# A change to a kernel

A Trainium2 kernel in raw Bass for eight cores. Each change is traced through the code before it is run; then its result is given, and at the end why.

## The inputs

From the reference program:

~~~python
kernel_name = 'mk_flamingo_gated_d1_seqx_r2_fdb9d1'
~~~

The reference program's inputs, by name, type and shape, before any split over the cores:

~~~text
x: float32 [2, 1024, 2048]
ctx_4096: float32 [2, 2048, 2048]
g_xattn: float32 [1]
g_ffn: float32 [1]
L0_xattn_x1_scale: float32 [1]
L0_xattn_x1_zp: float32 [1]
L0_xattn_x2_scale: float32 [1]
L0_xattn_x2_zp: float32 [1]
L0_ffn_qweight: int32 [8, 2048, 64]
L0_ffn_lut4: float32 [2048, 16]
L0_ffn_lut8: float32 [2048, 256]
L0_ffn_bias: float32 [2048]
~~~

## The kernel

This version passes the check below. Parts that the changes do not touch are left out, as marked.

~~~python
import numpy as np
import concourse.bass as bass
from concourse import mybir
from contextlib import ExitStack
F32 = mybir.dt.float32
F16 = mybir.dt.float16
I32 = mybir.dt.int32
I16 = mybir.dt.int16
U8 = mybir.dt.uint8
ALU = mybir.AluOpType
ACT = mybir.ActivationFunctionType
AX = mybir.AxisListType
P = 128
CORES, B, S, D = 8, 2, 1024, 2048
TOK = 512
COLS = 1024
NT = TOK // P
KT = D // P
NC = 512
CH = D // NC
KP = 4
PIECES = KT // KP
OT = COLS // P
UNITS = 2 * OT
UI = D // 2
HALVES = 2 * NT
ROWS = 4
BANKS = 4
FILL = 4
WORDS = D // 32
LEVELS = 16
LEAVES = LEVELS // 2
SELECTS = LEAVES - 1
LAST = UNITS - 1
BATCHES = OT // 2
EPS = 1e-5
MID = 128.0
BIT0_AFTER = (1, 5, 9)
PAIRS = ((0, 1), (2, 3))
Q1_BANKS = (2, 3, 4, 5, 2, 5, 3, 5)
ORDER = ([(0, t) for t in range(NT)] + [(1, t) for t in range(NT)] + [(c, t) for pair in PAIRS for c in (2, 3) for t in pair])
ROWS_AFTER = {(5, 3): (0, 1), (5, 4): (2, 3), (6, 5): (4, 5), (6, 6): (6, 7)}
Y_BANKS = 2
AHEAD = 3
PAIRED = 4
TOP = 1024.0
TOP_WORD = float(np.array([0x64006400], np.int32).view(np.float32)[0])
QUAD = 32
FILL_AFTER = {9: 8, 12: 9, 15: 10, 18: 11, 20: 12, 24: 13, 26: 14, 28: 15}
SUBTRACT_AFTER = {8: 7} | {half + 1: m for half, m in FILL_AFTER.items() if m != UNITS - 1}
SQUARES = tuple((t, part) for pair in PAIRS for part in range(2) for t in pair)
X1_AFTER = {0: (0, 1), 2: (2, 3), 3: (4, 5), 5: (6, 7)}
X1_OUT_AFTER = {5: (0, 1), 6: (2, 3), 7: (4, 5), 8: (6, 7)}
EARLY = 12
Y_AFTER = {6: 0, 7: 1, 9: 2, 10: 3, 12: 4, 13: 5}
NSCALE = 1024.0
BITS = 0x01010101
LEAF_ORDER = ((0, 0), (1, 1), (3, 2), (2, 3), (5, 4), (7, 5), (6, 6), (4, 7))
def act_leaves(n):
    return (0, 3) if n >= 9 else (0,) if n == 0 else ()
def pool_leaves(n):
    return [i for i, _ in LEAF_ORDER if i not in act_leaves(n)]
def act_made(n, i):
    return sum(len(act_leaves(m)) for m in range(n)) + act_leaves(n)[::-1].index(i) + 1
def pool_made(n, i):
    return sum(len(pool_leaves(m)) for m in range(n)) + pool_leaves(n).index(i) + 1
class Count:
    def __init__(self):
        self.n = 0
    def tick(self):
        self.n += 1
        return self.n
def build(nc, x, ctx, par6, qplanes, lut4, bias, out):
    es = ExitStack()
    with es:
        def sb(name, shape, dt):
            return es.enter_context(nc.sbuf_tensor(name, shape, dt))
        def pb(name, shape, dt):
            return es.enter_context(nc.psum_tensor(name, shape, dt))
        def sem(name):
            return es.enter_context(nc.semaphore(name))
# ... lines 82 to 113 left out
        ident32 = sb("ident32", [P, P], F32)
        negative = sb("negative", [P, P], F16)
# ... lines 116 to 128 left out
        NEG_VAR, ROOT, HALF, GAIN = range(4)
        off = sb("off", [P, NT], F32)
        INV, ERR, RSTD, MEAN_R, SQ_EPS, SUM = range(6)
# ... lines 132 to 140 left out
        tp = pb("tp", [P, 2, NC], F32)
# ... lines 142 to 162 left out
        w_full, w_hi, w_rest, w_out = sem("w_full"), sem("w_hi"), sem("w_rest"), sem("w_out")
# ... lines 164 to 169 left out
        b0_ready, masks_made = sem("b0_ready"), sem("masks_made")
        act_leaf_made, pool_leaf_made, selected = sem("act_leaf_made"), sem("pool_leaf_made"), sem("selected")
        f_done, y_scaled, y_ready, y_last = sem("f_done"), sem("y_scaled"), sem("y_ready"), sem("y_last")
        out_done = [sem("out_done0"), sem("out_done1")]
        def select_parts(n):
            return (slice(0, UI // 2), slice(UI // 2, UI)) if n == LAST else (slice(0, UI),)
        def w_blocks(n, v, e):
            k = 8 * (n % 2)
            return wT(n // 2)[:, k + v.start:k + v.stop, e]
        def w_banks(v):
            return tp[:, :, :].rearrange("p v (k m) -> p (v k) m", m=P)[:, v]
        def first_leaf(n):
            return leaf[:, 0] if n % AHEAD == 0 else leaf0[:, n % AHEAD - 1]
        def wT(o):
            return wT_lower[:, o] if o < OT // 2 else wT_upper[:, o - OT // 2]
        def nth(c, t):
            return ORDER.index((c, t)) + 1
        def bank(c, t):
            return acc[:, t] if c < 2 else acc[:, 2 * (c - 2) + t % 2]
        def q1_bank(n):
            v = Q1_BANKS[n]
            return acc_half[:, v] if v < BANKS else tp_half[:, v - BANKS]
        def n_banks(n):
            pair = tp[:, :, :] if n % 2 else acc[:, 2 * (n // ROWS):2 * (n // ROWS) + 2]
            return pair.rearrange("p v (s m) -> p (v s) m", m=P)
        def row_slot(n):
            return rown[:, n % 2 if n < ROWS else n % ROWS]
        def n_part(n, e, s=slice(0, 8)):
            t, u = n // 2, n % 2
            return nT[:, :, e, t * P:(t + 1) * P].rearrange("p (s u) m -> p u s m", u=2)[:, u, s]
        def b0_bytes(n):
            o, h = n // 2, n % 2
            v = b0[:, (o // 2) % 2, o % 2, 4 * h:4 * h + 4].rearrange("p s w -> p (s w)")
            return v.bitcast(U8)
        block = es.enter_context(nc.Block())
        @block.sync
        def _(sp):
            sp.dma_start(par[:, :], par6.partition_broadcast(P)).then_inc(par_in, 16)
            sp.dma_start(lut[:, :, :], lut4.rearrange("(t p) v -> p t v", p=P)).then_inc(lut_in, 16)
            def load_planes(g):
                sp.dma_start(qw[:, g % 2].rearrange("p t b w -> p t (b w)"), q_v[:, 2 * g:2 * g + 2]).then_inc(qw_in[g % 2], 16)
            def load_ctx(c, j):
                if c:
                    sp.wait_ge(ctx_scaled, PIECES * (c - 1) + j + 1)
                sp.dma_start(ctx_st[:, j], ctx_v[:, j * KP:(j + 1) * KP, c * NC:(c + 1) * NC]).then_inc(ctx_in[j], 16)
            load_planes(0)
            for t in range(NT):
                sp.dma_start(xs[:, t], x_v[t]).then_inc(x_in[t], 16)
                if t == 1:
                    load_ctx(0, 0)
            for j in range(1, PIECES):
                load_ctx(0, j)
            sp.dma_start(bia[:, :], bias.rearrange("(t p) -> p t", p=P), allow_slow_non_contiguous=True).then_inc(bias_in, 16)
            load_planes(1)
            for c in range(1, CH):
                for j in range(PIECES):
                    load_ctx(c, j)
            for g in range(2, BATCHES):
                sp.wait_ge(masks_made, 4 * (g - 1))
                sp.wait_ge(b0_ready, g - 1)
                load_planes(g)
            for o in range(OT):
                if o < len(Y_AFTER):
                    sp.wait_ge(y_ready, o + 1)
                else:
                    sp.wait_ge(y_last, o - len(Y_AFTER) + 1)
                sp.dma_start(out[o * P:(o + 1) * P, :], o_st[:, o % 2]).then_inc(out_done[o % 2], 16)
            for s in range(2):
                sp.wait_ge(out_done[s], 16 * (OT // 2))
        @block.gpsimd
        def _(pool):
            G = nc.gpsimd
            pool.memset(byte_bits[:, 0:1], BITS).then_inc(bits_set, 1)
            pool.memset(top[:, :], TOP_WORD).then_inc(top_ready, 1)
            for s in (2, 3):
                pool.memset(top_slots[:, s], TOP_WORD).then_inc(rows_topped, 1)
            pool.memset(ones[:, :], 1.0).then_inc(ones_ready, 1)
            pool.memset(ident[:, :], 0.0).then_inc(ident_zero, 1)
            pool.memset(ident32[:, :], 0.0).then_inc(ident_zero, 1)
            pool.memset(negative[:, :], 0.0).then_inc(ident_zero, 1)
            pool.wait_ge(ident_zero, 3)
            for eye, one in ((ident, 1.0), (ident32, 1.0), (negative, -1.0)):
                pool.affine_select(out=eye[:, :], in_=eye[:, :], compare_op=ALU.not_equal, fill=one, base=0,
                                   pattern=[[-1, P]], channel_multiplier=1).then_inc(ident_ready, 1)
            def leaf_made(n, i):
                freed = dict(LEAF_ORDER)[i]
                if i == 0:
                    if n >= AHEAD:
                        pool.wait_ge(w_full, 2 * (n - AHEAD) + 2)
                elif n:
                    pool.wait_ge(selected, SELECTS * (n - 1) + freed)
                G.tensor_scalar(leaf[:, i] if i else first_leaf(n), b0_bytes(n), lutd[:, n // 2, i:i + 1],
                                lut[:, n // 2, 2 * i:2 * i + 1], ALU.mult, ALU.add).then_inc(pool_leaf_made, 1)
            def leaves(n):
                pool.wait_ge(b0_ready, n // 4 + 1)
                for a, i in enumerate(pool_leaves(n)):
                    leaf_made(n, i)
                    if (n, a) == (1, 0):
                        scale(NT - 1)
                    for m in ROWS_AFTER.get((n, a), ()):
                        n_rows(m)
            def scale(t):
                pool.wait_ge(ln_ready, 3)
                for h in range(2):
                    v = slice(h * UI, (h + 1) * UI)
                    if h:
                        pool.wait_ge(row_clipped, h)
                    G.tensor_scalar(rounded, xs[:, t, v], lq[:, 0, t:t + 1], lq[:, 1, t:t + 1], ALU.mult, ALU.add).then_inc(row_rounded, 1)
                    pool.wait_ge(row_rounded, h + 1)
                    G.tensor_scalar(rowq_bytes[:, t, v, 0], rounded, 255.0, 0.0, ALU.min, ALU.max).then_inc(row_clipped, 1)
            def n_rows(n):
                t, u = n // 2, n % 2
                pool.wait_ge(ln_ready, 4 + t // 2)
                if n < ROWS:
                    pool.wait_ge(a_done, nth(CH - 1, 1))
                    if n >= 2:
                        pool.wait_ge(n_full, n - 1)
                else:
                    pool.wait_ge(a_done, len(ORDER))
                    pool.wait_ge(n_full, ROWS)
                G.tensor_scalar(row_slot(n), xs[:, t, u * UI:(u + 1) * UI], lnx[:, 0, t:t + 1], lnx[:, 1, t:t + 1],
                                ALU.mult, ALU.add).then_inc(n_scaled, 1)
            def out_add(o):
                pool.wait_ge(y_scaled, o + 1)
                pool.wait_ge(x1_out, o + 1)
                G.tensor_tensor(o_st[:, o % 2], o_st[:, o % 2], x1T[:, o // 2, o % 2], ALU.add).then_inc(y_ready, 1)
            def zero_points():
                pool.wait_ge(der_ready, 1)
                pool.wait_ge(ones_ready, 1)
                G.tensor_scalar(c1m[:, 0], ones[:, 0:P], der[:, C1:C1 + 1], 0.0, ALU.mult, ALU.add).then_inc(cm_hi, 1)
                G.tensor_scalar(cz[:, :], ones[:, :], der[:, CZP:CZP + 1], 0.0, ALU.mult, ALU.add).then_inc(cz_ready, 1)
                pool.wait_ge(cm_hi, 1)
                G.tensor_scalar(c1m[:, 1], c1m[:, 0], -1.0, der[:, C1:C1 + 1], ALU.mult, ALU.add).then_inc(cm_ready, 1)
            pool.wait_ge(lut_ready, 1)
            leaves(0)
            zero_points()
            for n in range(1, UNITS):
                if n - 3 in Y_AFTER:
                    out_add(Y_AFTER[n - 3])
                leaves(n)
            out_add(Y_AFTER[LAST - 2])
        @block.scalar
        def _(act):
            A = nc.scalar
            def root(n, t):
                act.wait_ge(var_ready, n if n < 4 else 2 * n - 3)
                A.activation(ln[:, ROOT, t], ln[:, NEG_VAR, t], ACT.Sqrt, scale=-1.0).then_inc(root_ready, 1)
            def leaves(n):
                if n >= UNITS:
                    return
                act.wait_ge(b0_ready, n // 4 + 1)
                for i in act_leaves(n)[::-1]:
                    if i == 0 and n >= AHEAD:
                        act.wait_ge(w_full, 2 * (n - AHEAD) + 2)
                    if i:
                        act.wait_ge(selected, SELECTS * (n - 1) + dict(LEAF_ORDER)[i])
                    A.activation(first_leaf(n) if i == 0 else leaf[:, i], b0_bytes(n), ACT.Identity,
                                 bias=lut[:, n // 2, 2 * i:2 * i + 1], scale=lutd[:, n // 2, i:i + 1]).then_inc(act_leaf_made, 1)
            def top_slot(s):
                act.wait_ge(top_ready, 1)
                A.activation(top_slots[:, s], top[:, 0:1].broadcast_to([P, 2048]), ACT.Copy).then_inc(slots_topped, 1)
            def scale(t):
                if t == 0:
                    act.wait_ge(rows_topped, 2)
                act.wait_ge(ln_ready, min(t, 2) + 1)
                A.activation(rowq_bytes[:, t, :, 0], xs[:, t], ACT.Relu, bias=lq[:, 1, t:t + 1],
                             scale=lq[:, 0, t:t + 1]).then_inc(row_scaled, 1)
            def q1_copy(n):
                t, h = n // 2, n % 2
                act.wait_ge(q1_full, n + 1)
                A.activation(q1T[:, t, 8 * h:8 * h + 8].rearrange("p k m -> p (k m)"), q1_bank(n), ACT.Copy,
                             bias=-(MID + TOP)).then_inc(q1_out, 1)
            def r_high():
                act.wait_ge(r_full, 2)
                A.activation(r_hl[:, :], tp[:, 0], ACT.Identity, bias=der[:, KC1:KC1 + 1]).then_inc(r_hi, 1)
            def r_low():
                act.wait_ge(r_rest, 1)
                low = slice(2 * QUAD, P)
                A.activation(r_hl[low, :], tp[low, 0], ACT.Identity, bias=der[low, KC1:KC1 + 1]).then_inc(r_lo, 1)
            def ctx_scale(c, j):
                act.wait_ge(ctx_in[j], 16 * (c + 1))
                if c == 0:
                    act.wait_ge(slots_topped, 2)
                if c == 1:
                    act.wait_ge(q1_full, HALVES)
                if c >= 2:
                    act.wait_ge(a_done, NT * (c - 1))
                A.activation(q2_bytes[:, c % 2, j * KP:(j + 1) * KP, :, 0], ctx_st[:, j], ACT.Relu, bias=par[:, Z2:Z2 + 1],
                             scale=der[:, RS2:RS2 + 1]).then_inc(ctx_scaled, 1)
            def x1_square(t, part):
                act.wait_ge(shift_ready, 3)
                act.wait_ge(x1_added, nth(CH - 1 if part else CH - 2, t))
                v = slice((CH - 1) * NC, D) if part else slice(0, (CH - 1) * NC)
                if t or part:
                    act.wait_ge(x1_squared, SQUARES.index((t, part)))
                A.activation(unread[:, v], xs[:, t, v], ACT.Square, bias=shift[:, t:t + 1],
                             accum_out=squares[:, part, t:t + 1]).then_inc(x1_squared, 1)
            def w_high(n, v=slice(0, 8)):
                act.wait_ge(w_full, 2 * n + v.stop // 4)
                A.activation(w_blocks(n, v, 0), w_banks(v), ACT.Copy).then_inc(w_hi, (v.stop - v.start) // 4)
            def w_low(n, v=slice(0, 8)):
                act.wait_ge(w_rest, 2 * n + v.stop // 4)
                A.activation(w_blocks(n, v, 1), w_banks(v), ACT.Copy).then_inc(w_out, (v.stop - v.start) // 4)
            def unit_step(n):
                if PAIRED + 1 < n <= EARLY:
                    w_low(n - 1)
                w_high(n)
                if n >= EARLY:
                    w_low(n)
                leaves(n + 2)
                for o in X1_OUT_AFTER.get(n, ()):
                    x1_copy(o)
                if n in Y_AFTER:
                    y_scale(Y_AFTER[n])
            def y_scale(o):
                act.wait_ge(f_done, o + 1)
                if o >= 2:
                    act.wait_ge(out_done[o % 2], 16 * (o // 2))
                A.activation(o_st[:, o % 2], acc[:, o % Y_BANKS], ACT.Copy, scale=ro[:, 0, o:o + 1]).then_inc(y_scaled, 1)
            def x1_copy(o):
                act.wait_ge(x1_full, o + 1)
                A.activation(x1T[:, o // 2, o % 2], acc[:, Y_BANKS + o % 2], ACT.Identity, bias=ro[:, 1, o:o + 1]).then_inc(x1_out, 1)
            def n_high(n):
                act.wait_ge(n_full, n + 1)
                A.activation(n_part(n, 0), n_banks(n), ACT.Copy).then_inc(n_hi, 1)
            def n_low(n):
                act.wait_ge(n_rest, n + 1)
                A.activation(n_part(n, 1), n_banks(n), ACT.Copy).then_inc(n_lo, 1)
            top_slot(0)
            act.wait_ge(par_in, 16)
            A.activation(der[:, TX:TX + 2], par[:, 4:6], ACT.Tanh).then_inc(tanh_ready, 1)
            top_slot(1)
            act.wait_ge(lut_ready, 1)
            leaves(0)
            root(1, slice(0, 1))
# ... lines 405 to 449 left out
            x1_square(3, 0)
            n_high(0)
            n_high(1)
            n_low(0)
            n_low(1)
            n_high(2)
            n_high(3)
            n_low(2)
            n_low(3)
            x1_square(2, 1)
            x1_square(3, 1)
            root(5, slice(2, 4))
            w_high(4)
            w_low(4)
            n_high(4)
            n_high(5)
            n_low(4)
            n_low(5)
            n_high(6)
            n_high(7)
            n_low(6)
            n_low(7)
            act.wait_ge(bias_in, 16)
            for n in range(PAIRED + 1, LAST - 1):
                unit_step(n)
            w_high(LAST - 1)
            w_low(LAST - 1)
            for v in (slice(0, 4), slice(4, 8)):
                w_high(LAST, v)
                w_low(LAST, v)
        @block.vector
        def _(dve):
            V = nc.vector
            own = Count()
            def after(v):
                dve.wait_ge(dve_done, v)
            def step(inst):
                inst.then_inc(dve_done, 1)
                return own.tick()
            def col(i):
                return der[:, i:i + 1]
            dve.wait_ge(bits_set, 1)
            for n in range(8):
                a = step(V.tensor_scalar(bit_of[:, n:n + 1], byte_bits[:, 0:1], n, None, ALU.logical_shift_left))
            after(a)
            dve.wait_ge(par_in, 16)
# ... lines 496 to 504 left out
            after(a)
            V.tensor_scalar(flag[:, :], col(CC1), 0.0, None, ALU.is_gt).then_inc(flag_ready, 1)
            for q in range(4):
                rows = slice(q * QUAD, (q + 1) * QUAD)
# ... lines 509 to 528 left out
            def tanh_used():
                dve.wait_ge(tanh_ready, 1)
                after(step(V.tensor_scalar(col(TFN), col(TF), 1.0 / NSCALE, None, ALU.mult)))
                a = step(V.tensor_scalar(ro[:, 0], rmax[:, 3], col(TFN), None, ALU.mult))
                after(a)
                V.tensor_tensor(col(ALPHA), col(SS), col(TX), ALU.mult).then_inc(der_ready, 1)
# ... lines 535 to 547 left out
            def unit(n):
                o, h = n // 2, n % 2
                if n:
                    dve.wait_ge(selected, SELECTS * n)
                words = qw[:, (o // 2) % 2, o % 2:o % 2 + 1, 1:4].rearrange("p a b w -> p b a w").broadcast_to([P, 3, 4, WORDS])
                bits = bit_of[:, 4 * h:4 * h + 4].rearrange("p (a s c) -> p a s c", a=1, c=1).broadcast_to([P, 3, 4, WORDS])
                V.tensor_tensor(mk_words[:, :, :, :], words, bits, ALU.bitwise_and).then_inc(masks_made, 1)
                dve.wait_ge(masks_made, n + 1)
                yield
                L = [first_leaf(n), *(leaf[:, i] for i in range(1, LEAVES))]
                for v, part in enumerate(select_parts(n)):
                    yield from tree(n, L, part, SELECTS * (n + v))
            def tree(n, L, part, before):
                def made(i):
                    if i in act_leaves(n):
                        dve.wait_ge(act_leaf_made, act_made(n, i))
                    else:
                        dve.wait_ge(pool_leaf_made, pool_made(n, i))
                def choose(dst, bit, src, fresh=(), results=0):
                    for i in fresh:
                        made(i)
                    if results:
                        dve.wait_ge(selected, before + results)
                    V.copy_predicated(L[dst][:, part], mk_bytes[:, bit - 1, part], L[src][:, part]).then_inc(selected, 1)
                choose(0, 1, 1, fresh=(0, 1))
                yield
                choose(2, 1, 3, fresh=(2, 3))
                yield
                choose(0, 2, 2, results=2)
                yield
                choose(4, 1, 5, fresh=(4, 5))
                yield
                choose(6, 1, 7, fresh=(6, 7))
                yield
                choose(4, 2, 6, results=5)
                yield
                choose(0, 3, 4, results=6)
                yield
            def some(steps):
                for _ in range(steps):
                    next(selects)
            def units():
                for n in range(UNITS):
                    yield from unit(n)
                    if n in BIT0_AFTER:
                        bit0(1 + BIT0_AFTER.index(n))
            def x_stats(t):
                dve.wait_ge(x_in[t], 16)
                for j in range(4):
                    a = step(V.bn_stats(st1[:, t, j], xs[:, t, j * NC:(j + 1) * NC]))
                after(a)
                step(V.bn_aggr(mv1[:, t], st1[:, t].rearrange("p a n -> p (a n)")))
            def root_of(n, t, between=lambda: None):
                between()
                dve.wait_ge(root_ready, n)
                after(step(V.reciprocal(lnp[:, INV, t], ln[:, ROOT, t])))
                after(step(V.tensor_tensor(ln[:, HALF, t], ln[:, NEG_VAR, t], lnp[:, INV, t], ALU.mult)))
                after(step(V.tensor_tensor(lnp[:, ERR, t], ln[:, HALF, t], lnp[:, INV, t], ALU.mult)))
                after(step(V.tensor_scalar(ln[:, GAIN, t], lnp[:, ERR, t], 0.5, 1.5, ALU.mult, ALU.add)))
                after(step(V.tensor_tensor(lnp[:, RSTD, t], ln[:, GAIN, t], lnp[:, INV, t], ALU.mult)))
            def normal_q1(n, t, between=lambda: None):
                after(own.n)
                V.tensor_scalar(ln[:, NEG_VAR, t], mv1[:, t, 1], -1.0, -EPS, ALU.mult, ALU.add).then_inc(var_ready, 1)
                V.tensor_scalar(shift[:, t], mv1[:, t, 0], -1.0, None, ALU.mult).then_inc(shift_ready, 1)
                dve.wait_ge(shift_ready, n)
                root_of(n, t, between)
                step(V.tensor_scalar(lq[:, 0, t], lnp[:, RSTD, t], col(RS1), None, ALU.mult))
                after(step(V.tensor_tensor(lnp[:, MEAN_R, t], shift[:, t], lnp[:, RSTD, t], ALU.mult)))
                V.tensor_scalar(lq[:, 1, t], lnp[:, MEAN_R, t], col(RS1), par[:, Z1:Z1 + 1], ALU.mult, ALU.add).then_inc(ln_ready, 1)
            def x1_add(c, t):
                dve.wait_ge(a_done, nth(c, t))
                v = xs[:, t, c * NC:(c + 1) * NC]
                V.scalar_tensor_tensor(v, bank(c, t), col(ALPHA), v, ALU.mult, ALU.add,
                                       accum_out=sums[:, t, c:c + 1]).then_inc(x1_added, 1)
            def x1_chunk(c, tiles=range(NT)):
                for t in tiles:
                    x1_add(c, t)
            def mean_n(pair):
                t = slice(pair[0], pair[-1] + 1)
                dve.wait_ge(x1_added, nth(CH - 1, pair[-1]))
                after(step(V.tensor_reduce(lnp[:, SUM, t], sums[:, t, :], AX.X, ALU.add)))
                step(V.tensor_scalar(mean2[:, t], lnp[:, SUM, t], 1.0 / D, None, ALU.mult))
                step(V.scalar_tensor_tensor(off[:, t], lnp[:, SUM, t], 1.0 / D, shift[:, t], ALU.mult, ALU.add))
                dve.wait_ge(x1_squared, SQUARES.index((pair[-1], 0)) + 1)
                step(V.tensor_scalar(square_rest[:, t], squares[:, 0, t], 1.0 / D, EPS, ALU.mult, ALU.add))
            def normal_n(n, pair, between):
                t = slice(pair[0], pair[-1] + 1)
                dve.wait_ge(x1_squared, SQUARES.index((pair[-1], 1)) + 1)
                after(own.n)
                after(step(V.scalar_tensor_tensor(lnp[:, SQ_EPS, t], squares[:, 1, t], 1.0 / D, square_rest[:, t], ALU.mult, ALU.add)))
                for m in pair:
                    V.scalar_tensor_tensor(ln[:, NEG_VAR, m:m + 1], off[:, m:m + 1], off[:, m:m + 1], lnp[:, SQ_EPS, m:m + 1],
                                           ALU.mult, ALU.subtract).then_inc(var_ready, 1)
                dve.wait_ge(var_ready, 2 * n - 3)
                root_of(n, t, between)
                step(V.tensor_scalar(lnx[:, 0, t], lnp[:, RSTD, t], NSCALE, None, ALU.mult))
                after(step(V.tensor_tensor(lnp[:, MEAN_R, t], mean2[:, t], lnp[:, RSTD, t], ALU.mult)))
                V.tensor_scalar(lnx[:, 1, t], lnp[:, MEAN_R, t], -NSCALE, None, ALU.mult).then_inc(ln_ready, 1)
            selects = units()
            bit0(0)
# ... lines 648 to 660 left out
            dve.wait_ge(bias_in, 16)
            step(V.tensor_scalar(ro[:, 1], bia[:, :], col(TF), None, ALU.mult))
            some(5)
            x1_chunk(1, PAIRS[1])
            some(4)
            x1_chunk(2, PAIRS[0])
            some(8)
            x1_chunk(3, PAIRS[0])
            mean_n(PAIRS[0])
            some(1)
            normal_n(4, PAIRS[0], lambda: some(1))
            x1_chunk(2, PAIRS[1])
            some(6)
            x1_chunk(3, PAIRS[1])
            mean_n(PAIRS[1])
            some(3)
            normal_n(5, PAIRS[1], lambda: some(1))
            for _ in selects:
                pass
            for o in range(len(Y_AFTER), OT):
                dve.wait_ge(f_done, o + 1)
                dve.wait_ge(x1_out, o + 1)
                dve.wait_ge(out_done[o % 2], 16 * (o // 2))
                V.scalar_tensor_tensor(o_st[:, o % 2], acc[:, o % Y_BANKS], ro[:, 0, o:o + 1], x1T[:, o // 2, o % 2],
                                       ALU.mult, ALU.add).then_inc(y_last, 1)
        @block.tensor
        def _(pe):
            T = nc.tensor
            def q1_fill(n):
                if n < HALVES - 2:
                    pe.wait_ge(row_scaled, n // 2 + 1)
                else:
                    pe.wait_ge(row_clipped, n - HALVES + 3)
                if n >= 4:
                    pe.wait_ge(q1_out, n - 1 - Q1_BANKS[n - 1::-1].index(Q1_BANKS[n]) + 1)
                for k in range(KT // 2):
                    last = T.transpose(q1_bank(n)[:, k * P:(k + 1) * P], rowq[:, n, k * P:(k + 1) * P], ident[:, :])
                last.then_inc(q1_full, 1)
            def row_sums(pair):
                pe.wait_ge(q1_out, 2 * pair[-1] + 2)
                m = slice(pair[0] * P, (pair[-1] + 1) * P)
                for k in range(KT):
                    last = T.matmul(tp[:, 0, m], ones[:, 0:P], q1T[:, pair[0]:pair[-1] + 1, k], start=k == 0 and pair[0] == 0,
                                    stop=k == KT - 1, skip_group_check=True)
                last.then_inc(r_full, 1)
            def r_subtract():
                pe.wait_ge(r_hi, 1)
                T.matmul(tp[:, 0], negative[:, :], r_hl[:, :], start=False, stop=True, skip_group_check=True).then_inc(r_rest, 1)
            def w_fill(n, halves=range(2)):
                for v in halves:
                    pe.wait_ge(selected, SELECTS * (n + 1 + (v if n == LAST else 0)))
                    if n == 0:
                        pe.wait_ge(r_lo, 1)
                    elif n == PAIRED:
                        pe.wait_ge(n_lo, 4)
                    elif n == PAIRED + 1:
                        pe.wait_ge(n_lo, 8)
                    if n:
                        pe.wait_ge(w_out, 2 * (n - 1) + v + 1)
                    for k in range(4):
                        last = T.matmul(tp[:, v, k * P:(k + 1) * P], first_leaf(n)[:, (4 * v + k) * P:(4 * v + k + 1) * P],
                                        ident32[:, :], start=k == 0, stop=True, is_transpose=True, skip_group_check=True)
                    last.then_inc(w_full, 1)
            def w_subtract(n, halves=range(2)):
                for v in halves:
                    pe.wait_ge(w_hi, 2 * n + (v + 1 if n == LAST else 2))
                    T.matmul(tp[:, v].rearrange("p (k m) -> p k m", m=P), negative[:, :], w_blocks(n, slice(4 * v, 4 * v + 4), 0),
                             start=False, stop=True, skip_group_check=True).then_inc(w_rest, 1)
            def n_fill(n):
                pe.wait_ge(n_scaled, n + 1)
                if n == 1:
                    pe.wait_ge(w_out, 2 * PAIRED)
                elif n == 5:
                    pe.wait_ge(w_out, 2 * PAIRED + 2)
                elif n % ROWS == 0:
                    pe.wait_ge(x1_added, nth(2 + n // ROWS, 3))
                else:
                    pe.wait_ge(n_lo, n - 1)
                rows = row_slot(n).rearrange("p (t s) -> p s t", s=8)
                for i in range(2 * FILL):
                    last = T.matmul(n_banks(n)[:, i], rows[:, i], ident32[:, :], start=i % FILL == 0, stop=True,
                                    is_transpose=True, skip_group_check=True)
                last.then_inc(n_full, 1)
            def n_subtract(n):
                pe.wait_ge(n_hi, n + 1)
                for v in range(2):
                    part = slice(FILL * v, FILL * v + FILL)
                    last = T.matmul(n_banks(n)[:, part], negative[:, :], n_part(n, 0, part), start=False, stop=True, skip_group_check=True)
                last.then_inc(n_rest, 1)
            def x1_fill(o):
                side = acc[:, Y_BANKS + o % 2]
                if o >= 2:
                    pe.wait_ge(x1_out, o - 1)
                for t in range(NT):
                    last = T.transpose(side[:, t * P:(t + 1) * P], xs[:, t, o * P:(o + 1) * P], ident32[:, :])
                last.then_inc(x1_full, 1)
            def off_middle(c, tiles):
                for t in tiles:
                    for e in range(2):
                        for k in range(KT):
                            T.matmul(bank(c, t), c1m[:, e], q2[:, c % 2, k], start=False, stop=False)
            def x1_piece(c, j, tiles):
                pe.wait_ge(ctx_scaled, PIECES * c + j + 1)
                if j == 0:
                    if c == 1:
                        pe.wait_ge(x1_added, nth(0, tiles[-1]))
                    elif c and tiles[0] == 0:
                        pe.wait_ge(x1_added, nth(1, 1 + 2 * (c - 2)))
                    elif c:
                        pe.wait_ge(x1_added, nth(c, 1))
                if j == PIECES - 1:
                    if c == 0 and tiles[0] == 0:
                        pe.wait_ge(cm_ready, 1)
                        pe.wait_ge(cz_ready, 1)
                        pe.wait_ge(r_lo, 1)
                    with pe.If(off_mid > 0):
                        off_middle(c, tiles)
                    pe.end_ifs()
                for t in tiles:
                    if c == 0:
                        pe.wait_ge(q1_out, 2 * t + j // 2 + 1)
                    if j == PIECES - 1:
                        T.matmul(bank(c, t), r_hl[:, t * P:(t + 1) * P], cz[:, :], start=False, stop=False)
                    for k in range(j * KP, (j + 1) * KP):
                        last = T.matmul(bank(c, t), q1T[:, t, k], q2[:, c % 2, k], start=k == 0, stop=k == KT - 1)
                    if j == PIECES - 1:
                        last.then_inc(a_done, 1)
            def ffn_pair(n, pair):
                o, h = n // 2, n % 2
                m = slice(pair[0] * P, (pair[-1] + 1) * P)
                pe.wait_ge(n_lo, 4 if pair[0] == 0 else 8)
                pe.wait_ge(w_out, 2 * n + 2)
                for k in range(8 * h, 8 * h + 8):
                    w = wT(o)[:, k]
                    T.matmul(acc[:, o, m], w[:, 0], nT[:, k, 0, m], start=k == 0, stop=False)
                    T.matmul(acc[:, o, m], w[:, 0], nT[:, k, 1, m], start=False, stop=False)
                    last = T.matmul(acc[:, o, m], w[:, 1], nT[:, k, 0, m], start=False, stop=k == KT - 1)
                if h == 1 and pair[0]:
                    last.then_inc(f_done, 1)
            def ffn(n):
                o, h = n // 2, n % 2
                dst = acc[:, o % Y_BANKS]
                if h == 0 and o >= Y_BANKS:
                    pe.wait_ge(y_scaled, o - Y_BANKS + 1)
                for v in range(2):
                    pe.wait_ge(w_out, 2 * n + v + 1)
                    for k in range(8 * h + 4 * v, 8 * h + 4 * v + 4):
                        w = wT(o)[:, k]
                        T.matmul(dst, w[:, 0], nT[:, k, 0], start=k == 0, stop=False)
                        T.matmul(dst, w[:, 0], nT[:, k, 1], start=False, stop=False)
                        last = T.matmul(dst, w[:, 1], nT[:, k, 0], start=False, stop=k == KT - 1)
                        if n == LAST - 1 and v == 1 and k == 8 * h + 5:
                            w_subtract(LAST, (0,))
                        if 2 * n + v in SUBTRACT_AFTER and k == 8 * h + 4 * v + 1:
                            w_subtract(SUBTRACT_AFTER[2 * n + v])
                        if n == LAST and v == 0 and k == 8 * h + 1:
                            w_fill(LAST, (1,))
                    if h == 1 and v == 1:
                        last.then_inc(f_done, 1)
                    if n == LAST and v == 0:
                        w_subtract(LAST, (1,))
                    if 2 * n + v in FILL_AFTER:
                        m = FILL_AFTER[2 * n + v]
                        w_fill(m, (0,) if m == LAST else range(2))
            pe.wait_ge(ident_ready, 3)
            pe.wait_ge(flag_ready, 1)
            off_mid = pe.value_load(flag[0:1, 0:1], min_val=0, max_val=1)
            p0, p1 = PAIRS
            for n in range(4):
                q1_fill(n)
            x1_piece(0, 0, p0)
            row_sums(p0)
            q1_fill(4)
            q1_fill(5)
            q1_fill(6)
            x1_piece(0, 1, p0)
            q1_fill(7)
            x1_piece(0, 0, p1)
            x1_piece(0, 1, p1)
            row_sums(p1)
# ... lines 841 to 862 left out
            x1_piece(2, 0, p1)
            x1_piece(2, 1, p1)
            x1_piece(3, 2, p0)
            x1_piece(3, 3, p0)
            w_subtract(2)
            x1_piece(2, 2, p1)
            x1_piece(2, 3, p1)
            w_fill(3)
            x1_piece(3, 0, p1)
            w_subtract(3)
            x1_piece(3, 1, p1)
            n_fill(0)
            x1_piece(3, 2, p1)
            n_fill(1)
            n_subtract(0)
            x1_piece(3, 3, p1)
            n_fill(2)
            n_subtract(1)
            n_fill(3)
            n_subtract(2)
            n_subtract(3)
            ffn_pair(0, p0)
            w_fill(4)
            ffn_pair(1, p0)
            w_subtract(4)
            ffn_pair(2, p0)
            n_fill(4)
            ffn_pair(3, p0)
            n_fill(5)
            n_subtract(4)
            n_fill(6)
            n_subtract(5)
            n_fill(7)
            n_subtract(6)
            n_subtract(7)
            for n in range(PAIRED):
                ffn_pair(n, p1)
                if n % 2 == 0:
                    w_fill(5 + n // 2)
                else:
                    w_subtract(5 + n // 2)
                for o in X1_AFTER.get(n, ()):
                    x1_fill(o)
            w_fill(7)
            for n in range(PAIRED, UNITS):
                ffn(n)
                for o in X1_AFTER.get(n, ()):
                    x1_fill(o)
def declare_and_build(nc):
    def given(name, shape, dt=F32):
        return nc.dram_tensor(name, shape, dt, kind="ExternalInput").ap()
    x = given("x", (TOK, D))
    ctx = given("ctx", (D, D))
    par6 = given("par6", (6,))
    planes = given("planes", (COLS, 4, WORDS), I32)
    lut4 = given("lut4", (COLS, LEVELS))
    bias = given("bias", (COLS,))
    out = nc.dram_tensor("out", (COLS, TOK), F32, kind="ExternalOutput").ap()
    build(nc, x, ctx, par6, planes, lut4, bias, out)
# ... lines 922 to 934 left out
        def own_first(a, axis):
            return np.roll(a, -h * (a.shape[axis] // 2), axis)
# ... lines 937 to 951 left out
~~~

## The check

Each version is built for the chip and then run in the instruction-level simulator with its race detector on. The run must end, and the outputs must be finite and agree with the reference within bounds. A version can fail by a data race, a semaphore race, a deadlock, NaN or inf, wrong values, a read of memory that it has not written, or a refusal by the build. The simulator fills memory that was never written with NaN and refuses most reads of bytes that still belong to an earlier tile.

## Change 1, to the kernel above

~~~diff
--- before.py
+++ after.py
@@ -33,6 +33,9 @@
 SELECTS = LEAVES - 1
 LAST = UNITS - 1
 BATCHES = OT // 2
+HALF_UNITS = (slice(0, 4), slice(4, 8))
+LAST_PARTS = (slice(0, 4), slice(4, 6), slice(6, 8))
+LAST_SELECTS = {4: 0, 6: SELECTS, 8: SELECTS + 1}
 EPS = 1e-5
 MID = 128.0
 BIT0_AFTER = (1, 5, 9)
@@ -46,11 +49,11 @@
 TOP = 1024.0
 TOP_WORD = float(np.array([0x64006400], np.int32).view(np.float32)[0])
 QUAD = 32
-FILL_AFTER = {9: 8, 12: 9, 15: 10, 18: 11, 20: 12, 24: 13, 26: 14, 28: 15}
-SUBTRACT_AFTER = {8: 7} | {half + 1: m for half, m in FILL_AFTER.items() if m != UNITS - 1}
+FILL_AFTER = {8: 8, 12: 9, 15: 10, 18: 11, 22: 12, 24: 13, 26: 14, 28: 15}
+SUBTRACT_AFTER = {half + 1: m for half, m in FILL_AFTER.items() if m != UNITS - 1}
 SQUARES = tuple((t, part) for pair in PAIRS for part in range(2) for t in pair)
-X1_AFTER = {0: (0, 1), 2: (2, 3), 3: (4, 5), 5: (6, 7)}
-X1_OUT_AFTER = {5: (0, 1), 6: (2, 3), 7: (4, 5), 8: (6, 7)}
+X1_AFTER = {5: (6, 7)}
+X1_OUT_AFTER = {8: (6, 7)}
 EARLY = 12
 Y_AFTER = {6: 0, 7: 1, 9: 2, 10: 3, 12: 4, 13: 5}
 NSCALE = 1024.0
@@ -177,6 +180,8 @@
             k = 8 * (n % 2)
             return wT(n // 2)[:, k + v.start:k + v.stop, e]
         def w_banks(v):
+            if v == LAST_PARTS[2]:
+                v = slice(0, 2)
             return tp[:, :, :].rearrange("p v (k m) -> p (v k) m", m=P)[:, v]
         def first_leaf(n):
             return leaf[:, 0] if n % AHEAD == 0 else leaf0[:, n % AHEAD - 1]
@@ -255,7 +260,7 @@
                 freed = dict(LEAF_ORDER)[i]
                 if i == 0:
                     if n >= AHEAD:
-                        pool.wait_ge(w_full, 2 * (n - AHEAD) + 2)
+                        pool.wait_ge(w_full, 4 * (n - AHEAD) + 4)
                 elif n:
                     pool.wait_ge(selected, SELECTS * (n - 1) + freed)
                 G.tensor_scalar(leaf[:, i] if i else first_leaf(n), b0_bytes(n), lutd[:, n // 2, i:i + 1],
@@ -320,7 +325,7 @@
                 act.wait_ge(b0_ready, n // 4 + 1)
                 for i in act_leaves(n)[::-1]:
                     if i == 0 and n >= AHEAD:
-                        act.wait_ge(w_full, 2 * (n - AHEAD) + 2)
+                        act.wait_ge(w_full, 4 * (n - AHEAD) + 4)
                     if i:
                         act.wait_ge(selected, SELECTS * (n - 1) + dict(LEAF_ORDER)[i])
                     A.activation(first_leaf(n) if i == 0 else leaf[:, i], b0_bytes(n), ACT.Identity,
@@ -365,13 +370,13 @@
                 A.activation(unread[:, v], xs[:, t, v], ACT.Square, bias=shift[:, t:t + 1],
                              accum_out=squares[:, part, t:t + 1]).then_inc(x1_squared, 1)
             def w_high(n, v=slice(0, 8)):
-                act.wait_ge(w_full, 2 * n + v.stop // 4)
-                A.activation(w_blocks(n, v, 0), w_banks(v), ACT.Copy).then_inc(w_hi, (v.stop - v.start) // 4)
+                act.wait_ge(w_full, 4 * n + v.stop // 2)
+                A.activation(w_blocks(n, v, 0), w_banks(v), ACT.Copy).then_inc(w_hi, (v.stop - v.start) // 2)
             def w_low(n, v=slice(0, 8)):
-                act.wait_ge(w_rest, 2 * n + v.stop // 4)
-                A.activation(w_blocks(n, v, 1), w_banks(v), ACT.Copy).then_inc(w_out, (v.stop - v.start) // 4)
+                act.wait_ge(w_rest, 4 * n + v.stop // 2)
+                A.activation(w_blocks(n, v, 1), w_banks(v), ACT.Copy).then_inc(w_out, (v.stop - v.start) // 2)
             def unit_step(n):
-                if PAIRED + 1 < n <= EARLY:
+                if 2 * PAIRED < n <= EARLY:
                     w_low(n - 1)
                 w_high(n)
                 if n >= EARLY:
@@ -462,21 +467,39 @@
             w_high(4)
             w_low(4)
             n_high(4)
+            w_high(5)
+            w_low(5)
+            n_low(4)
             n_high(5)
-            n_low(4)
+            n_high(6)
             n_low(5)
-            n_high(6)
+            n_low(6)
             n_high(7)
-            n_low(6)
             n_low(7)
             act.wait_ge(bias_in, 16)
-            for n in range(PAIRED + 1, LAST - 1):
+            w_high(6)
+            w_low(6)
+            x1_copy(0)
+            x1_copy(1)
+            y_scale(0)
+            w_high(7)
+            leaves(9)
+            w_low(7)
+            x1_copy(2)
+            x1_copy(3)
+            y_scale(1)
+            x1_copy(4)
+            x1_copy(5)
+            for n in range(2 * PAIRED, LAST - 1):
                 unit_step(n)
             w_high(LAST - 1)
             w_low(LAST - 1)
-            for v in (slice(0, 4), slice(4, 8)):
-                w_high(LAST, v)
-                w_low(LAST, v)
+            w_high(LAST, LAST_PARTS[0])
+            w_low(LAST, LAST_PARTS[0])
+            w_high(LAST, LAST_PARTS[1])
+            w_high(LAST, LAST_PARTS[2])
+            w_low(LAST, LAST_PARTS[1])
+            w_low(LAST, LAST_PARTS[2])
         @block.vector
         def _(dve):
             V = nc.vector
@@ -563,7 +586,7 @@
                         dve.wait_ge(act_leaf_made, act_made(n, i))
                     else:
                         dve.wait_ge(pool_leaf_made, pool_made(n, i))
-                def choose(dst, bit, src, fresh=(), results=0):
+                def choose(dst, bit, src, fresh=(), results=0, part=part):
                     for i in fresh:
                         made(i)
                     if results:
@@ -581,7 +604,12 @@
                 yield
                 choose(4, 2, 6, results=5)
                 yield
-                choose(0, 3, 4, results=6)
+                if n == LAST and part.start:
+                    middle = (part.start + part.stop) // 2
+                    choose(0, 3, 4, results=6, part=slice(part.start, middle))
+                    choose(0, 3, 4, results=6, part=slice(middle, part.stop))
+                else:
+                    choose(0, 3, 4, results=6)
                 yield
             def some(steps):
                 for _ in range(steps):
@@ -673,8 +701,8 @@
             some(6)
             x1_chunk(3, PAIRS[1])
             mean_n(PAIRS[1])
-            some(3)
-            normal_n(5, PAIRS[1], lambda: some(1))
+            some(5)
+            normal_n(5, PAIRS[1], lambda: None)
             for _ in selects:
                 pass
             for o in range(len(Y_AFTER), OT):
@@ -706,32 +734,32 @@
             def r_subtract():
                 pe.wait_ge(r_hi, 1)
                 T.matmul(tp[:, 0], negative[:, :], r_hl[:, :], start=False, stop=True, skip_group_check=True).then_inc(r_rest, 1)
-            def w_fill(n, halves=range(2)):
-                for v in halves:
-                    pe.wait_ge(selected, SELECTS * (n + 1 + (v if n == LAST else 0)))
+            def w_fill(n, parts=HALF_UNITS):
+                for v in parts:
+                    pe.wait_ge(selected, SELECTS * (n + 1) + (LAST_SELECTS[v.stop] if n == LAST else 0))
                     if n == 0:
                         pe.wait_ge(r_lo, 1)
                     elif n == PAIRED:
                         pe.wait_ge(n_lo, 4)
-                    elif n == PAIRED + 1:
+                    elif n == PAIRED + 2:
                         pe.wait_ge(n_lo, 8)
                     if n:
-                        pe.wait_ge(w_out, 2 * (n - 1) + v + 1)
-                    for k in range(4):
-                        last = T.matmul(tp[:, v, k * P:(k + 1) * P], first_leaf(n)[:, (4 * v + k) * P:(4 * v + k + 1) * P],
-                                        ident32[:, :], start=k == 0, stop=True, is_transpose=True, skip_group_check=True)
-                    last.then_inc(w_full, 1)
-            def w_subtract(n, halves=range(2)):
-                for v in halves:
-                    pe.wait_ge(w_hi, 2 * n + (v + 1 if n == LAST else 2))
-                    T.matmul(tp[:, v].rearrange("p (k m) -> p k m", m=P), negative[:, :], w_blocks(n, slice(4 * v, 4 * v + 4), 0),
-                             start=False, stop=True, skip_group_check=True).then_inc(w_rest, 1)
+                        pe.wait_ge(w_out, 4 * n + 2 if v == LAST_PARTS[2] else 4 * (n - 1) + (v.stop + 3) // 4 * 2)
+                    for i, k in enumerate(range(v.start, v.stop)):
+                        last = T.matmul(w_banks(v)[:, i], first_leaf(n)[:, k * P:(k + 1) * P],
+                                        ident32[:, :], start=i == 0, stop=True, is_transpose=True, skip_group_check=True)
+                    last.then_inc(w_full, (v.stop - v.start) // 2)
+            def w_subtract(n, parts=HALF_UNITS):
+                for v in parts:
+                    pe.wait_ge(w_hi, 4 * n + (v.stop // 2 if n == LAST else 4))
+                    T.matmul(w_banks(v), negative[:, :], w_blocks(n, v, 0),
+                             start=False, stop=True, skip_group_check=True).then_inc(w_rest, (v.stop - v.start) // 2)
             def n_fill(n):
                 pe.wait_ge(n_scaled, n + 1)
                 if n == 1:
-                    pe.wait_ge(w_out, 2 * PAIRED)
+                    pe.wait_ge(w_out, 4 * PAIRED)
                 elif n == 5:
-                    pe.wait_ge(w_out, 2 * PAIRED + 2)
+                    pe.wait_ge(w_out, 4 * PAIRED + 8)
                 elif n % ROWS == 0:
                     pe.wait_ge(x1_added, nth(2 + n // ROWS, 3))
                 else:
@@ -789,7 +817,7 @@
                 o, h = n // 2, n % 2
                 m = slice(pair[0] * P, (pair[-1] + 1) * P)
                 pe.wait_ge(n_lo, 4 if pair[0] == 0 else 8)
-                pe.wait_ge(w_out, 2 * n + 2)
+                pe.wait_ge(w_out, 4 * n + 4)
                 for k in range(8 * h, 8 * h + 8):
                     w = wT(o)[:, k]
                     T.matmul(acc[:, o, m], w[:, 0], nT[:, k, 0, m], start=k == 0, stop=False)
@@ -803,25 +831,28 @@
                 if h == 0 and o >= Y_BANKS:
                     pe.wait_ge(y_scaled, o - Y_BANKS + 1)
                 for v in range(2):
-                    pe.wait_ge(w_out, 2 * n + v + 1)
+                    pe.wait_ge(w_out, 4 * n + (3 if n == LAST and v else 2 * v + 2))
                     for k in range(8 * h + 4 * v, 8 * h + 4 * v + 4):
+                        if n == LAST and k == 8 * h + 6:
+                            pe.wait_ge(w_out, 4 * n + 4)
                         w = wT(o)[:, k]
                         T.matmul(dst, w[:, 0], nT[:, k, 0], start=k == 0, stop=False)
                         T.matmul(dst, w[:, 0], nT[:, k, 1], start=False, stop=False)
                         last = T.matmul(dst, w[:, 1], nT[:, k, 0], start=False, stop=k == KT - 1)
                         if n == LAST - 1 and v == 1 and k == 8 * h + 5:
-                            w_subtract(LAST, (0,))
+                            w_subtract(LAST, LAST_PARTS[:1])
                         if 2 * n + v in SUBTRACT_AFTER and k == 8 * h + 4 * v + 1:
                             w_subtract(SUBTRACT_AFTER[2 * n + v])
-                        if n == LAST and v == 0 and k == 8 * h + 1:
-                            w_fill(LAST, (1,))
+                        if n == LAST and k == 8 * h + 2:
+                            w_fill(LAST, LAST_PARTS[1:2])
                     if h == 1 and v == 1:
                         last.then_inc(f_done, 1)
                     if n == LAST and v == 0:
-                        w_subtract(LAST, (1,))
+                        w_fill(LAST, LAST_PARTS[2:])
+                        w_subtract(LAST, LAST_PARTS[1:])
                     if 2 * n + v in FILL_AFTER:
                         m = FILL_AFTER[2 * n + v]
-                        w_fill(m, (0,) if m == LAST else range(2))
+                        w_fill(m, LAST_PARTS[:1] if m == LAST else HALF_UNITS)
             pe.wait_ge(ident_ready, 3)
             pe.wait_ge(flag_ready, 1)
             off_mid = pe.value_load(flag[0:1, 0:1], min_val=0, max_val=1)
@@ -875,9 +906,10 @@
             x1_piece(3, 2, p1)
             n_fill(1)
             n_subtract(0)
-            x1_piece(3, 3, p1)
+            x1_piece(3, 3, p1[:1])
+            n_subtract(1)
             n_fill(2)
-            n_subtract(1)
+            x1_piece(3, 3, p1[1:])
             n_fill(3)
             n_subtract(2)
             n_subtract(3)
@@ -887,23 +919,30 @@
             w_subtract(4)
             ffn_pair(2, p0)
             n_fill(4)
+            w_fill(5)
             ffn_pair(3, p0)
+            w_subtract(5)
+            n_subtract(4)
             n_fill(5)
-            n_subtract(4)
             n_fill(6)
             n_subtract(5)
+            n_subtract(6)
             n_fill(7)
-            n_subtract(6)
             n_subtract(7)
-            for n in range(PAIRED):
-                ffn_pair(n, p1)
-                if n % 2 == 0:
-                    w_fill(5 + n // 2)
-                else:
-                    w_subtract(5 + n // 2)
-                for o in X1_AFTER.get(n, ()):
-                    x1_fill(o)
+            w_fill(6)
+            ffn_pair(0, p1)
+            w_subtract(6)
+            x1_fill(0)
+            x1_fill(1)
+            ffn_pair(1, p1)
             w_fill(7)
+            ffn_pair(2, p1)
+            w_subtract(7)
+            x1_fill(2)
+            x1_fill(3)
+            ffn_pair(3, p1)
+            x1_fill(4)
+            x1_fill(5)
             for n in range(PAIRED, UNITS):
                 ffn(n)
                 for o in X1_AFTER.get(n, ()):
~~~

### Trace

1. The diff, hunk by hunk:
   - Constants: `HALF_UNITS`, `LAST_PARTS`, `LAST_SELECTS`; new `FILL_AFTER`, `SUBTRACT_AFTER`, `X1_AFTER` and `X1_OUT_AFTER`.
   - `w_banks`: blocks 6:8 of the last unit map to blocks 0:2 of `tp`, which is bank 0.
   - Pool and ACT leaf 0 waits, `w_high` and `w_low`: `w_full`, `w_hi`, `w_rest` and `w_out` go from 2 to 4 counts per unit.
   - ACT tail: units 5 to 7 are unrolled among n, x1 and y copies; the last unit has three parts.
   - DVE: the final select of the last tree is split; `some(5)` before `normal_n(5)`.
   - PE: `w_fill`, `w_subtract`, `n_fill`, `ffn_pair` and `ffn` waits are rescaled; `x1_piece(3, 3)` is split around `n_subtract(1)` and `n_fill(2)`; units 5 to 7 are reordered.

2. Counts. An ordinary `w_fill(n)` adds 2+2 to `w_full`, and `w_high(n)` waits `4n + 4` and adds 4. For n=0 the values are 4, 4. For n=9, `w_high` waits 40. For n=15 the parts give 62, 63, 64. The fill's `w_out` wait `4 * (n - 1) + (v.stop + 3) // 4 * 2` adds 2 for stop 4, and 4 for stops 6 and 8. Leaf 0 of unit n waits for `4 * (n - 3) + 4`, the fill of unit n-3. `n_fill(1)` waits 16 (unit 3) and `n_fill(5)` waits 24 (unit 5). All agree.

3. Split select. At LAST, part 0 ends at `selected` 112. Part 1 has six selects to 118, then columns 512:768 at 119 and 768:1024 at 120. `LAST_SELECTS` gives 112, 119, 120. Blocks 4 and 5 are columns 512:768, so each fill has its data. No pool leaf follows unit 15, so the extra count disturbs nobody.

4. Does reuse of bank 0 by part 2 destroy part 0?
   - `w_fill(LAST, LAST_PARTS[2:])` waits `w_out` 62, which is `w_low` of part 0. Its first transpose has `start=True`; the Trainium skill's PSUM page says this clears bits over the whole bank, and later columns then overwrite. Blocks 2 and 3 are already out.
   - ACT runs high0, low0, high1, high2, low1, low2. PE fills part 1 at k=10, fills part 2, then subtracts part 1 at `w_hi` 63 and part 2 at 64.
   - While PE fills bank 0, ACT can read only bank 1; while PE subtracts in bank 1, ACT reads bank 0. At `w_hi` 64 ACT reads bank 1 for low1 and PE writes bank 0. There is no collision and no circle.
   - `ffn(LAST)` waits 62 for k 8..11, 63 for k=12, 13 and 64 before k=14.

5. Units 4 to 7, in the order of waits.
   - PE: `n_fill(4)`, `w_fill(5)`, `w_subtract(5)`, `n_subtract(4)`, `n_fill(5)`, `n_fill(6)`, `n_subtract(5)`, `n_subtract(6)`, `n_fill(7)`, `n_subtract(7)`.
   - ACT: high n4, high w5, low w5, low n4, high n5, high n6, low n5, low n6, high n7, low n7.
   - `w_fill(5)` waits `w_out` 18 and 20, met by `w_low(4)`; the last n data in `tp`, n=3, left before `w_fill(4)` (`n_lo` 4). `n_fill(5)` waits 24. `n_fill(6)` on `acc[2:4]` waits `n_lo` 5. `n_fill(7)` waits `n_lo` 6, which needs only `n_rest` 6. `w_fill(6)` waits `n_lo` 8. All close.

6. The x1 fills. `x1_fill(0)` into `acc[2]` comes after `w_fill(6)`, so after `n_lo` 8. Fill 2 waits `x1_out` 1, and fills 4 and 5 wait 3 and 4. ACT reaches copies 2 and 3 after `w_low(7)`, whose `w_rest` 32 precedes `x1_fill(2)` on PE. `y_scale(0)` needs `f_done` 1 from `ffn_pair(1, p1)`, and `y_scale(1)` needs `ffn_pair(3, p1)`, both issued before anything that waits on them. `leaves(9)` needs `selected` 58, in unit 8, whose leaf 0 needs `w_full` 24. The dropped `leaves(7)` and `leaves(8)` calls made no leaves.

7. Steady loop. `w_fill(8)` after half 8 waits up to 32, met by `w_low(7)`. `unit_step(8)` skips a second `w_low(7)`, since 8 < 8 is false. `x1_copy(6)` there waits for `x1_fill(6)` after `ffn(5)`, which needs only `x1_out` 5; PE does not need unit 9 by then. Middle: fill 12 at half 22 waits up to 48, from `w_low(11)` in step 12, after subtract 11 at half 19; subtract 12 is at half 23. `ffn(12)` needs `w_out` 50 and `y_scaled` 5, both from step 12. Fills 13, 14, 15 at 24, 26, 28 have subtracts at 25, 27 and at k=5 of `ffn(14)`. No circle.

8. The split `x1_piece(3, 3)`. `n_fill(2)` writes `acc[0:2]`, while tile 3 is still summed in `acc[3]`: different banks. `n_fill(0)` had waited `x1_added` 14 for those banks, and n=2 waits `n_lo` 1. `n_subtract(1)` needs `n_hi` 2, which ACT reaches without tile 3. Does ACT writing `nT` for n=2 during tile 3 touch live operands? n=0 and n=1 already write all k of `nT`, and could do so before tile 3 in the passing order, so the new overlap adds other columns of the same rows. The allocation lines are left out.

9. Can tile 3 now wait for itself? `n_fill(2)` needs `n_scaled` 3, made by the pool after leaf (5, 4). That leaf is i=5, freed 4, so it waits `selected` 7*4+4 = 32. DVE makes these selects before `x1_chunk(3, PAIRS[1])`, where it blocks for `a_done` 16. Each unit takes 8 steps, so 32 selects need 37 steps. Printed steps before that chunk: 5+4+8+1+1+6 = 25, and the rest lie in the left-out lines. The passing code required leaf (5, 3), `selected` 31, before the same chunk, since `n_fill(0)` preceded it: at least 36 steps. The new order needs one more than that floor. If the total is exactly 36, PE, pool and DVE lock; with 37 or more it closes. The printed lines do not settle it.

10. If it closes, the remainder of that stretch works: `n_rows(3)` needs `n_full` 2, `n_fill(3)` needs `n_lo` 2 from the moved `n_subtract(1)`, and `some(5)` touches unit 5 leaves not held back by later PE work. `normal_n(5)` waits for squares that follow `n_low(3)` on ACT; none needs a further select before `w_fill(4)`.

11. Forecast: the rescaled counts, bank reuse and reordered chains all close. The one place left open is the DVE step total in step 9, where a deadlock needs exactly the minimal hidden count. The riskiest new access, the bank 0 refill for blocks 6:8, is closed by the wait `4 * n + 2 if v == LAST_PARTS[2]`. A pass is the likelier result, with deadlock the alternative.

Verdict before the run: it passes the check (chance of passing: 77 in 100).

### Result

The version passed the check. It also gave the right result on a Trainium2 chip.

## Why change 1 passed

A near version failed with a data race:

~~~text
PsumBankConflict: PSUM bank conflict (core 0): Activation READ(tp) and the earlier PE WRITE(tp) both use PSUM bank 5, partitions 0-31, and nothing orders them: the earlier instruction is PE instruction #1108 and engine Activation is only synchronized with PE instructions through #1103.
Prior Instruction I-3272 :  PE Matmult out=[dt.float32@tp_set+896:[[1024, 128], [1, 128]]] in=[dt.float32@ident32_set:[[128, 128], [1, 128]], dt.float32@leaf_set+896:[[8192, 128], [1, 128]]] start_tensor_calc=False stop_tensor_calc=True is_transpose=True tile_size=(128, 128) tile_position=(0, 0)  update:S[w_full]++1
[cut]
~~~

From that version to this one:

~~~diff
--- before.py
+++ after.py
@@ -181,4 +181,6 @@
             return wT(n // 2)[:, k + v.start:k + v.stop, e]
         def w_banks(v):
+            if v == LAST_PARTS[2]:
+                v = slice(0, 2)
             return tp[:, :, :].rearrange("p v (k m) -> p (v k) m", m=P)[:, v]
         def first_leaf(n):
@@ -743,8 +745,8 @@
                         pe.wait_ge(n_lo, 8)
                     if n:
-                        pe.wait_ge(w_out, 4 * (n - 1) + v.stop // 2)
-                    for k in range(v.start, v.stop):
-                        last = T.matmul(tp[:, k // 4, k % 4 * P:(k % 4 + 1) * P], first_leaf(n)[:, k * P:(k + 1) * P],
-                                        ident32[:, :], start=k % 4 == 0, stop=True, is_transpose=True, skip_group_check=True)
+                        pe.wait_ge(w_out, 4 * n + 2 if v == LAST_PARTS[2] else 4 * (n - 1) + (v.stop + 3) // 4 * 2)
+                    for i, k in enumerate(range(v.start, v.stop)):
+                        last = T.matmul(w_banks(v)[:, i], first_leaf(n)[:, k * P:(k + 1) * P],
+                                        ident32[:, :], start=i == 0, stop=True, is_transpose=True, skip_group_check=True)
                     last.then_inc(w_full, (v.stop - v.start) // 2)
             def w_subtract(n, parts=HALF_UNITS):
~~~

The most fragile place is the last unit, now read out in three parts while PE refills `tp`. PSUM must be kept apart by bank, not by address: the skill's PSUM page says so, and the message enforces it.

In the near version the part for blocks 6:8 was written at `tp[:, k // 4, ...]`. For k=7 that is float offset 512+384=896, exactly the message's `tp_set+896`, in the same bank as blocks 4:6. Its `w_out` wait was 4*14+4=60, already met by unit 14. ACT could therefore copy blocks 4:6 while PE transposed 6:8. The reader is likely `w_high(LAST, LAST_PARTS[1])`; the cut message names only an Activation read.

Here `v = slice(0, 2)` in `w_banks` puts blocks 6:8 into the first `tp` bank. The wait `4 * n + 2 if v == LAST_PARTS[2]`, 62, holds that refill until `w_low` of part 0 has read the bank. `start=i == 0` clears that bank's bits only, so part 1's coming subtraction in the other bank still accumulates. Afterwards ACT and PE alternate: subtract 1 waits `w_hi` 63 while ACT may read the first bank, and subtract 2 waits 64 while ACT may read the second.

The trace in hindsight. The forecast was right. Step 4 decided it: it found the refill of bank 0, the wait for 62 and the alternation of banks, which are what separate this version from the near one. Recounted: selects end at 112, 119 and 120; `n_fill(5)` waits 24; select 32 falls in step 32+5=37, and the printed steps before that chunk sum to 25. Step 9 stayed open on left-out DVE lines, and steps 10 and 11 leaned on it. The passing run settles that doubt: at least 37 steps precede the wait for `a_done` 16. Step 8 rested in part on the left-out allocation of `nT`; the run reports no race there.

To carry over. When a PSUM readout is cut into smaller parts, check for each refill which bank the other engine may still be reading, not only which columns, and that the refill's wait covers the last reader of the bank it reuses.
